# A change to a kernel

A Trainium2 kernel in Tile. Each change is traced through the code before it is run; then its result is given, and at the end why.

## The inputs

From the reference program:

~~~python
kernel_name = 'mk_adj_preln_d4_adj_64_70db6f'
~~~

The reference program's inputs, by name, type and shape:

~~~text
x: float32 [4096, 64]
adj: float32 [4096, 4096]
L0_gnn_intent_embeds: float32 [4096, 32]
L0_gnn_W_sp: float32 [6, 64, 32]
L0_gnn_a_sp: float32 [6, 64]
L0_gnn_W_int: float32 [2, 64, 32]
L0_gnn_a_int: float32 [2, 64]
L0_gnn_W_out: float32 [256, 64]
L0_gnn_a_out: float32 [128]
L1_gnn_r: float32 [1]
L1_gnn_w_att: float32 [128, 1]
L1_gnn_b_att: float32 [1]
L2_gnn_W: float32 [128, 64]
L2_gnn_b: float32 [64]
L3_gnn_weight: float32 [64, 64]
L3_gnn_bias: float32 [64]
~~~

## The kernel

This version passes the check below. Parts that the changes do not touch are left out, as marked.

~~~python
# ... lines 1 to 4 stand in the diff
from concourse import bass_isa, mybir
from concourse.masks import make_identity
from concourse._compat import with_exitstack
F32 = mybir.dt.float32
BF16 = mybir.dt.bfloat16
F16 = mybir.dt.float16
F8 = mybir.dt.float8e4
I32 = mybir.dt.int32
I8 = mybir.dt.int8
I16 = mybir.dt.int16
U8 = mybir.dt.uint8
# ... lines 16 to 18 left out
PSUM = bass.MemoryType.PSUM
DRAM = bass.MemoryType.DRAM
RMAX = bass_isa.ReduceOp.max
P = 128
N = 4096
NB = N // P
D = 64
G = 512
NG = N // G
GB = G // P
JT = 4
NQ = NB // JT
# ... lines 31 to 51 left out
HW = N // 2
NS = HW // G
HB = NB // 2
# ... lines 55 to 58 left out
LO = float(1 << 11)
DVE_STEP = 6
SPREAD = 18.0
# ... lines 62 to 83 left out
):
    nc = tc.nc
    NH, F, O = W_sp.shape[0] + W_int.shape[0], W_sp.shape[1], W_sp.shape[2]
# ... lines 87 to 91 left out
    HO = NH * O
    D1 = D + 1
    cpool = ctx.enter_context(tc.tile_pool(name="const", bufs=1))
    npool = ctx.enter_context(tc.tile_pool(name="nodes", bufs=1))
    spool = ctx.enter_context(tc.tile_pool(name="small", bufs=2))
# ... lines 97 to 99 left out
    ones = cpool.tile([P, P], F32, name="ones")
# ... lines 101 to 120 left out
    def over(col, width):
        return col.unsqueeze(2).to_broadcast([P, col.shape[1], width])
    def small(name, width=NB):
        return spool.tile([P, width], F32, name=name, tag=name)
    def layernorm_relu():
        with tc.tile_pool(name="ln", bufs=1) as wide:
# ... lines 127 to 140 left out
    def transpose_to(dst, src, cols, pool, engine_copy):
        ps = pool.tile([P, G], F32, name="tr", tag="misc")
        for b, s in enumerate(src):
            nc.tensor.transpose(ps[:cols, b * P : (b + 1) * P], s, ident)
        engine_copy(dst, ps[:cols, : len(src) * P])
    def row_of(cols, pool):
        ps = pool.tile([P, G], F32, name="row", tag="misc")
# ... lines 148 to 157 left out
        ps = ps_pool.tile([P, GB, width], F32, name="sumsT", tag="misc")
# ... lines 159 to 213 left out
        lp = l0.enter_context(tc.tile_pool(name="l0", bufs=1))
# ... lines 215 to 237 left out
            ps_acc = ha.enter_context(tc.tile_pool(name="ps_acc", bufs=6, space=PSUM))
# ... lines 239 to 331 left out
                    ps_acc.tile([P, G], F32, name=f"acc{k}", tag="acc") for k in range(NH // 2)
# ... lines 333 to 422 left out
        lp = l1.enter_context(tc.tile_pool(name="l1", bufs=1))
        wide = l1.enter_context(tc.tile_pool(name="l1wide", bufs=2))
        work = l1.enter_context(tc.tile_pool(name="l1work", bufs=3))
        ps_acc = l1.enter_context(tc.tile_pool(name="ps_vacc", bufs=2, space=PSUM))
        ps_dist = l1.enter_context(tc.tile_pool(name="ps_dist", bufs=2, space=PSUM))
        ps = l1.enter_context(tc.tile_pool(name="ps_l1", bufs=2, space=PSUM))
# ... lines 429 to 531 left out
                            pn = ps_dist.tile([P, G], F32, name="pn", tag="pn")
                            nc.tensor.matmul(pn, lhsT=LDn[:, js], rhs=XA[:, gi], start=True, stop=True)
                            pd = ps_dist.tile([P, G], F32, name="pd", tag="pd")
# ... lines 535 to 611 left out
        lp = l2.enter_context(tc.tile_pool(name="l2", bufs=1))
        work = l2.enter_context(tc.tile_pool(name="l2work", bufs=2))
        ps_acc = l2.enter_context(tc.tile_pool(name="ps_nacc", bufs=2, space=PSUM))
        ps = l2.enter_context(tc.tile_pool(name="ps_l2", bufs=3, space=PSUM))
        w2 = lp.tile([2 * D, D], F32, name="w2")
        nc.gpsimd.dma_start(w2, W2)
        b2t = lp.tile([P, D], F32, name="b2t")
# ... lines 619 to 623 left out
            acc = ps_acc.tile([D1, G], F32, name="nacc", tag="nacc")
# ... lines 625 to 636 left out
            cat = work.tile([P, GB, 2 * D], F32, name="cat", tag="cat")
# ... lines 638 to 640 left out
            cT = work.tile([P, G], F32, name="cT", tag="cT")
            transpose_to(cT, [cat[:, b, :] for b in range(GB)], P, ps, nc.scalar.copy)
            pz = ps.tile([P, GB, D], F32, name="pz", tag="misc")
# ... lines 644 to 647 left out
            zt = work.tile([P, GB, D], F32, name="zt", tag="zt")
# ... lines 649 to 652 left out
            sq = work.tile([P, GB, D], F32, name="sq2", tag="sq2")
# ... lines 654 to 663 left out
    with ExitStack() as l3:
        lp = l3.enter_context(tc.tile_pool(name="l3", bufs=1))
        work = l3.enter_context(tc.tile_pool(name="l3work", bufs=3))
        ps_acc = l3.enter_context(tc.tile_pool(name="ps_sacc", bufs=2, space=PSUM))
        ps = l3.enter_context(tc.tile_pool(name="ps_l3", bufs=2, space=PSUM))
# ... lines 669 to 673 left out
        aft = lp.tile([P, P], F32, name="aft")
# ... lines 675 to 683 left out
        after = lp.tile([P, P], BF16, name="after")
# ... lines 685 to 690 left out
        for g in range(NG):
# ... lines 692 to 695 left out
            pz = ps.tile([P, GB, D], F32, name="psup", tag="misc")
# ... lines 697 to 701 left out
        for g in range(NG):
            acc = ps_acc.tile([D, G], F32, name="sacc", tag="sacc")
            later = None
            for q in reversed(range(NQ)):
                at = load_adj(g, q)
                m = work.tile([P, JT, G], BF16, name="m3", tag="m3")
# ... lines 708 to 768 left out
):
    nc = tc.nc
    NH, F, O = W_sp.shape[0] + W_int.shape[0], W_sp.shape[1], W_sp.shape[2]
# ... lines 772 to 776 left out
    HO = NH * O
# ... lines 778 to 781 left out
    cpool = ctx.enter_context(tc.tile_pool(name="const", bufs=1))
    npool = ctx.enter_context(tc.tile_pool(name="nodes", bufs=1))
    spool = ctx.enter_context(tc.tile_pool(name="small", bufs=2))
# ... lines 785 to 787 left out
    ones = cpool.tile([P, P], F32, name="ones")
# ... lines 789 to 791 left out
    def const(value, name):
        t = consts[:, len(const_names) : len(const_names) + 1]
        const_names.append(name)
# ... lines 795 to 803 left out
    x = npool.tile([P, NB, D], F32, name="x")
    halves = [slice(b, b + NB // 2) for b in range(0, NB, NB // 2)]
    def load_x(form="(b p) f -> p b f"):
        for bs in halves:
# ... lines 808 to 814 stand in the diff
            t,
            adjT[q * JT * P : (q + 1) * JT * P, g * G : (g + 1) * G].rearrange(
                "(t p) i -> p t i", p=P
# ... lines 818 to 821 left out
    def in_order():
# ... lines 823 to 825 left out
        start = next(k for k in reversed(range(len(traced))) if traced[k] is mark) + 1
# ... lines 827 to 838 left out
                last[i.engine] = i
    def over(col, width):
        return col.unsqueeze(2).to_broadcast([P, col.shape[1], width])
# ... lines 842 to 854 stand in the diff
    def norm_steps(bs, wide, tag, act=True):
        nb = bs.stop - bs.start
        hb = h[:, bs]
        mean = small("ln_mean", NB // 2)[:, 0:nb]
        nc.vector.tensor_reduce(mean, x[:, bs], AX.X, ALU.add)
        yield False
        nc.vector.tensor_scalar(mean, mean, 1.0 / D, None, ALU.mult)
        nc.vector.tensor_tensor(hb, x[:, bs], over(mean, D), ALU.subtract)
        yield False
        sq = wide.tile([P, nb, D], F32, name="ln_sq", tag=tag)
        if act:
            nc.scalar.activation(sq, hb, AF.Square)
        else:
            nc.vector.tensor_tensor(sq, hb, hb, ALU.mult)
        yield act
        var = small("ln_var", NB // 2)[:, 0:nb]
        nc.vector.tensor_reduce(var, sq, AX.X, ALU.add)
        nc.scalar.activation(var, var, AF.Sqrt, bias=eps_t, scale=1.0 / D)
        yield True
        nc.vector.reciprocal(var, var)
        nc.vector.scalar_tensor_tensor(hb, hb, 0.0, over(var, D), ALU.max, ALU.mult)
        yield False
    def layernorm_relu(pool=None, tag="wide"):
        with ExitStack() as ln:
            wide = pool or ln.enter_context(tc.tile_pool(name="ln", bufs=2))
# ... lines 880 to 882 left out
    def transpose_to(dst, src, cols, pool, engine_copy):
        ps = pool.tile([P, G], F32, name="tr", tag="misc")
        for b, s in enumerate(src):
            nc.tensor.transpose(ps[:cols, b * P : (b + 1) * P], s, ident)
        engine_copy(dst, ps[:cols, : len(src) * P])
    def row_of(cols, pool):
        ps = pool.tile([P, G], F32, name="row", tag="misc")
# ... lines 890 to 899 left out
        ps = ps_pool.tile([P, GB, width], F32, name="sumsT", tag="misc")
# ... lines 901 to 913 left out
    with ExitStack() as l0:
        lp = l0.enter_context(tc.tile_pool(name="l0", bufs=1))
# ... lines 916 to 983 left out
        mask_d = [
            [dram.tile([P, JT, HW], U8, name=f"edges{q}_{hf}") for hf in range(2)]
            for q in range(NQ)
        ]
# ... lines 988 to 1034 left out
        def split_edges(pool, srow, negs, edges, n, step=DVE_STEP, others=True, bufs=2):
# ... lines 1036 to 1164 left out
            rows = spool.tile([P, 1], F32, name="rows")
# ... lines 1166 to 1208 left out
                pzs = [work.tile([P, NB // 2, O], F32, name="pz", tag="pz") for _ in halves]
# ... lines 1210 to 1260 left out
        with ExitStack() as ha:
            hp = ha.enter_context(tc.tile_pool(name="heads", bufs=2))
# ... lines 1263 to 1265 left out
            ps_acc = ha.enter_context(tc.tile_pool(name="ps_acc", bufs=1, space=PSUM))
# ... lines 1267 to 1290 left out
            for hf in range(2):
# ... lines 1292 to 1300 left out
                for hd in range(NH):
# ... lines 1302 to 1320 left out
                    if hf == 0 and hd + 1 < NH:
                        zt = free[hd % 2]
# ... lines 1323 to 1355 left out
                    for j0 in range(0, NB, 2):
# ... lines 1357 to 1362 left out
                        edges = mres[q][:, t0 : t0 + 2, :]
# ... lines 1364 to 1396 left out
                        for i, j in enumerate(range(j0, j0 + 2)):
# ... lines 1398 to 1414 left out
                            if first:
                                with behind(sums):
                                    add_up(
                                        dm,
                                        YD[:, j].rearrange("p c h -> p (c h)"),
                                        lambda k, q=q, j=j: mres[q].bitcast(F8)[
                                            :, j % JT, k * G : (k + 1) * G
# ... lines 1422 to 1425 left out
                        if j0 == 0 and not first:
                            inside([False])
                        if hf == 0 and hd > 0 and j0 % (NB // 2) == 8 and later:
                            transfers_after(B.bitcast(U8)[0:1, 0, 0:4], *later.pop(0))
                        if hf == 0 and first and j0 // 2 < NB // 4:
                            with behind(sums, *done_at):
                                other_products(j0 // 2)
                        if hf == 0 and first and j0 == NB // 2:
                            load_products(zt, hd + 1)
                        if j0 >= (NB // 2 + 4 if first else NB // 2 - 4):
# ... lines 1436 to 1444 stand in the diff
                        nc.vector.tensor_scalar(em4, dsum, 0.0, None, ALU.is_equal)
                        pf = ps.tile([P, GB, NS, NH], F32, name="pf", tag="misc")
                        for b in range(GB):
# ... lines 1448 to 1454 left out
                        for k in range(NS):
# ... lines 1456 to 1460 left out
                        nc.vector.tensor_tensor(
                            fme, fme, emh.unsqueeze(1).to_broadcast([P, NH, HB]), ALU.add
# ... lines 1463 to 1472 left out
                    ev = by_g
# ... lines 1474 to 1478 left out
                    else:
                        nc.scalar.copy(ev[:, 1, :], accB)
                    nc.scalar.copy(ev[:, 2, :], accC)
                    def finish_unit(hf=hf, hd=hd, ev=ev, fme=fme):
                        wh = wn[:, hf * HB : (hf + 1) * HB, hd]
                        num = x.rearrange("p b d -> p (b d)").rearrange("p (b c) -> p b c", b=HB)
                        nm = work.tile([P, HB, O], F32, name="nm", tag="nm")
                        rd = work.tile([P, HB], F32, name="rd", tag="rd", bufs=2)
                        def by_block(s):
                            pt = ps.tile([P, GB, NS, O], F32, name="pt", tag="misc")
                            for b in range(GB):
                                nc.tensor.transpose(
                                    pt[:, b].rearrange("p k o -> p (k o)"),
                                    ev[:, s, b * P : (b + 1) * P],
                                    ident,
                                )
                            return pt
                        def grouped(t):
# ... lines 1497 to 1518 stand in the diff
                        ng = by_g[:, 3].rearrange("p (b o) -> p b o", o=O)
                        nc.scalar.activation(ng, nm, AF.Relu, scale=-1.0)
                        nc.scalar.activation(ng, ng, AF.Exp, scale=-1.0)
                        nc.vector.scalar_tensor_tensor(
                            num[:, :, (hd % 4) * O : (hd % 4 + 1) * O], ng, -1.0, nm, ALU.add, ALU.max
                        )
                        if hd % 4 < 3:
# ... lines 1526 to 1535 stand in the diff
                                    pw[:, b, :],
                                    lhsT=hT[:, b * P : (b + 1) * P],
                                    rhs=rho[:, c, :],
                                    start=True,
                                    stop=True,
                                )
                            ws = who[:, hf * HB + bq * GB : hf * HB + (bq + 1) * GB, :]
                            if c == 0:
# ... lines 1544 to 1551 stand in the diff
        lq = ctx.enter_context(tc.tile_pool(name="l1", bufs=1))
        KX = 8
        KA = D + KX
# ... lines 1555 to 1557 left out
        nc.gpsimd.dma_start(rt, r_in.unsqueeze(0).to_broadcast([P, 1]))
        nc.vector.scalar_tensor_tensor(rabs, rt, -1.0, rt, ALU.mult, ALU.max)
        nc.vector.reciprocal(sqc, rabs)
        nc.vector.tensor_tensor(cc, rt, rt, ALU.mult)
        nc.vector.reciprocal(cc, cc)
# ... lines 1563 to 1592 left out
        MOV = lq.tile([P, N], BF16, name="MOV")
# ... lines 1594 to 1665 left out
        def layer1_sides(bs, ps, aug):
            for b0 in range(bs.start, bs.stop, OB):
                sides = (XC, C_XL, P), (LC, C_XH, P), (XH, C_XH2, KA), (LH, C_XH3, KA)
                for i, (dst, c, cols) in enumerate(sides):
                    pt = ps.tile([P, OB * P], F16, name="trd", tag="misc")
# ... lines 1671 to 1677 left out
        def layer1_scores(work, ps):
# ... lines 1679 to 1690 left out
            rows = work.tile([3 * NB, P], BF16, name="prows", bufs=1)
# ... lines 1692 to 1695 left out
        HO2 = N // 4
        NK = HO2 // G
        OB = HO2 // P
        with ExitStack() as ob:
            hp = ob.enter_context(tc.tile_pool(name="outatt", bufs=1))
            work = ob.enter_context(tc.tile_pool(name="owork", bufs=2))
            ps_acc = ob.enter_context(tc.tile_pool(name="ps_oacc", bufs=6, space=PSUM))
# ... lines 1703 to 1735 left out
            m3 = spool.tile([P, 4], F32, name="m3")
# ... lines 1737 to 1741 left out
            with in_order():
# ... lines 1743 to 1754 left out
                m3 = col_maxs(m3, 4, "omax", hp)
# ... lines 1756 to 1764 left out
                def parts(g, i):
# ... lines 1766 to 1768 left out
                    pz = work.tile([P, NB // 4, D], F32, name="pzo", tag="pzo")
# ... lines 1770 to 1793 left out
                nc.vector.tensor_scalar(
                    wno, who[:, :, D], m3[:, 0:1], EXP_CAP, ALU.add, ALU.min
# ... lines 1796 to 1799 left out
                pss = ps.tile([P, D], F32, name="psso", tag="misc")
                nc.tensor.matmul(pss, lhsT=ones, rhs=wsum, start=True, stop=True)
                mean = hp.tile([P, NK, D], F32, name="omean")
                nc.vector.tensor_scalar(mean[:, 0], pss, Qo, 1.0 / N, ALU.mult, ALU.mult)
# ... lines 1804 to 1808 left out
                nc.scalar.copy(meano[:, :, 0, :], mean)
                nc.vector.tensor_tensor(
                    meano[:, :, 1, :], mean, meano[:, :, 0, :], ALU.subtract
# ... lines 1812 to 1818 stand in the diff
                YC.rearrange("p (n i) s d -> p n i (s d)", i=2)[:, 1::4],
                -1.0,
                None,
                ALU.mult,
            )
            def finish_unit(u, evs):
                evD, evB, evC = evs[0], evs[1 : 1 + NK], evs[1 + NK :]
                w2 = wno[:, u * OB : (u + 1) * OB].rearrange("p (k b) -> p b k", k=NK)
                pd = ps.tile([P, GB, 3, NK], F32, name="pdo", tag="misc")
                for b in range(GB):
                    nc.tensor.matmul(
                        pd[:, b].rearrange("p i k -> p (i k)"),
                        lhsT=evD[:, b * P : (b + 1) * P],
                        rhs=fold_4.rearrange("p i k -> p (i k)"),
                        start=True,
                        stop=True,
                    )
                rd = work.tile([P, GB, NK], F32, name="rdo", tag="rdo")
                dk = work.tile([P, GB, NK], F32, name="dko", tag="dko")
                nc.vector.tensor_scalar(rd, pd[:, :, 2], 0.0, VAL, ALU.is_equal, ALU.mult)
                nc.vector.tensor_tensor(rd, rd, pd[:, :, 2], ALU.add)
                nc.vector.tensor_tensor(dk, pd[:, :, 0], w2, ALU.mult)
                nc.vector.tensor_tensor(dk, dk, pd[:, :, 1], ALU.subtract)
                nc.vector.tensor_tensor(dk, dk, rd, ALU.add)
                nc.vector.tensor_scalar(dk, dk, 1e-30, None, ALU.max)
                nc.vector.reciprocal(dk, dk)
                nc.vector.tensor_scalar(dk, dk, Mo, None, ALU.mult)
                for k in range(NK):
                    nm = work.tile([P, GB, D], F32, name="nmo", tag="nmo")
                    for ev, fold, first in ((evB[k], fold_3, True), (evC[k], fold_1, False)):
                        pn = ps.tile([P, GB, D], F32, name="pno", tag="misc")
                        for b in range(GB):
                            nc.tensor.matmul(
                                pn[:, b, :],
                                lhsT=ev[:, b * P : (b + 1) * P],
                                rhs=fold,
                                start=True,
                                stop=True,
                            )
                        if first:
                            nc.vector.tensor_tensor(nm, pn, over(w2[:, :, k], D), ALU.mult)
                        else:
                            nc.vector.tensor_tensor(nm, nm, pn, ALU.add)
                    nc.vector.tensor_tensor(nm, nm, over(dk[:, :, k], D), ALU.mult)
                    nc.scalar.activation(nm, nm, AF.Tanh)
                    b0 = u * OB + k * GB
                    xg = x[:, b0 : b0 + GB, :]
                    nc.vector.tensor_tensor(xg, xg, nm, ALU.add)
            pending = None
            for u in range(4):
                us = slice(u * HO2, (u + 1) * HO2)
                hs = slice((u % 2) * HO2, (u % 2 + 1) * HO2)
                accB, accC = (
                    [ps_acc.tile([P, G], F32, name="acco", tag="acc") for _ in range(NK)]
# ... lines 1873 to 1875 left out
                for q in range(NQ):
# ... lines 1877 to 1884 left out
                    for t in range(0, JT, 2):
                        j0 = q * JT + t
                        edges = m[:, t : t + 2, :]
# ... lines 1888 to 1925 left out
                    if q == 0 and pending:
                        finish_unit(*pending)
                        beside = layer1_nodes(slice((u - 1) * OB, u * OB), work, aug)
                        pending = None
# ... lines 1930 to 1938 left out
                for k in range(NK):
                    ev = work.tile([P, G], F32, name="evB", tag="evB", bufs=NK)
# ... lines 1941 to 1991 left out
    def pairs_fast(es, VT):
# ... lines 1993 to 2001 left out
        work = es.enter_context(tc.tile_pool(name="pfwork", bufs=2))
# ... lines 2003 to 2006 left out
        edges, sig, far, accs, squares = {}, {}, {}, {}, {}
        with ExitStack() as ss:
            ps_u = ss.enter_context(tc.tile_pool(name="ps_u", bufs=2, space=PSUM))
            ps_l = ss.enter_context(tc.tile_pool(name="ps_l", bufs=2, space=PSUM))
# ... lines 2011 to 2027 left out
                    pl = ps_l.tile([P, G], F32, name="pl", tag="pl")
# ... lines 2029 to 2046 left out
                pu = ps_u.tile([P, G], F32, name="pu", tag="pu")
# ... lines 2048 to 2167 left out
    def finish_steps(bs, VQ, VT, fold_v, pabs, f, f2, kp, pf, ac2, wide, ps):
# ... lines 2169 to 2174 left out
        for g in range(bs.start // GB, bs.stop // GB):
            pt = ps.tile([P, GB, D1], F32, name="pvt", tag="misc")
# ... lines 2177 to 2244 left out
        yield from norm_steps(bs, wide, "fat")
    VALH = float(1 << 12)
    VBITS = 128.0
    def layers_fast(es, wide, *sums):
        HO2 = N // 4
        NK = HO2 // G
        cp = es.enter_context(tc.tile_pool(name="lconst", bufs=1))
        ids = ident.rearrange("p (q c) -> p q c", q=4)
        qsel = cp.tile([P, 4], F32, name="qsel")
        nc.vector.tensor_reduce(qsel, ids, AX.X, ALU.add)
        bsel = cp.tile([P, NB], F32, name="bsel")
        nc.vector.tensor_reduce(bsel, ids.rearrange("p q c -> p c q"), AX.X, ALU.add)
        fold_h = cp.tile([P, D], F32, name="fold_h")
# ... lines 2258 to 2271 stand in the diff
        nc.gpsimd.dma_start(b3t, b3.unsqueeze(0).to_broadcast([P, D]))
        sel = lp.tile([P, NB * O], BF16, name="sel")
        nc.gpsimd.memset(sel, 0.0)
        nc.gpsimd.memset(sel[:, :: O + 1], 1.0)
        HH, SS = (
            t.rearrange("p (b s d) -> p b s d", s=2, d=D)
            for t in (XA_all.bitcast(F16)[:, 0:N], XA_all.bitcast(F16)[:, N:])
        )
        aft = lp.tile([P, P], F32, name="aftf")
        nc.gpsimd.affine_select(
            out=aft,
            in_=ones,
            pattern=[[-1, P]],
            compare_op=ALU.is_gt,
            fill=0.0,
# ... lines 2287 to 2293 stand in the diff
            hs = wide.tile([P, QB, D], F32, name="hs", tag="fat")
            nc.scalar.activation(HH[:, bs, 0, :], h[:, bs], AF.Copy, scale=VALH)
            yield True
            ready.append(
                nc.vector.scalar_tensor_tensor(
                    hs, h[:, bs], VALH, HH[:, bs, 0, :], ALU.mult, ALU.subtract
                )
            )
            nc.scalar.activation(HH[:, bs, 1, :], hs, AF.Copy, scale=LO)
        quarters = [nodes(slice(b, b + QB)) for b in range(0, NB, QB)]
        with in_order():
            for quarter, after in zip(quarters, quarters[1:] + [iter(())]):
                most = 7
                for wait in quarter:
                    for _ in range(min(2, most) if wait else 0):
                        next(after, None)
                        most -= 1
        def not_before_nodes():
            return tc.issue_after(ready[-1].ins)
        with not_before_nodes():
            lat = lp.tile([P, P], BF16, name="lat")
            nc.vector.memset(lat, 0.0)
# ... lines 2316 to 2321 stand in the diff
                tri, ident, MAX_NEIGH * VBITS, aft, ALU.mult, ALU.add
            )
            blk = LD_all.bitcast(BF16)[:, 0 : NB * P].rearrange("p (b c) -> p b c", c=P)
            nc.vector.tensor_scalar(blk, over(bsel, P), -VBITS, None, ALU.mult)
            wsq = lp.tile([D, D], F32, name="wsq3")
            nc.vector.tensor_tensor(wsq, w3, w3, ALU.mult)
            pm3 = ps.tile([P, D], F32, name="pm3", tag="misc")
            nc.tensor.matmul(pm3, lhsT=ones[0:D, :], rhs=wsq, start=True, stop=True)
# ... lines 2330 to 2333 left out
            Q3 = lp.tile([P, 1], F32, name="Q3")
            nc.vector.reciprocal(Q3, M3)
            nc.vector.tensor_scalar(w3, w3, Q3[0:D], VAL, ALU.mult, ALU.mult)
# ... lines 2337 to 2443 stand in the diff
            pvs = {ik: ps_v.tile([P, G], F32, name="pv", tag="pv") for ik in both}
            for i, k in both:
                r = ((u + i) % 2 * NK + k) * O
                nc.tensor.matmul(
                    pvs[i, k],
                    lhsT=blk[r : r + O, j0 + i, :],
                    rhs=(late, late_x)[i][r : r + O, u // 2, :],
                    start=True,
                    stop=False,
                )
            for i, k in both:
# ... lines 2455 to 2470 stand in the diff
            return w
        def add_up(u, j0, w):
            if j0 == 0:
                accs[u] = [ps_acc.tile([P, G], F32, name="sacc", tag="sacc") for _ in range(NK)]
            for i, j in enumerate(range(j0, j0 + 2)):
                for k in range(NK):
                    nc.tensor.matmul(
                        accs[u][k],
                        lhsT=SS[:, j].rearrange("p s d -> p (s d)"),
# ... lines 2480 to 2483 left out
            if j0 + 2 < NB:
                return None
            ev = work.tile([P, NK, G], F32, name="ev3", tag="ev3")
            for k, acc in enumerate(accs.pop(u)):
                (nc.vector.tensor_copy if k else nc.scalar.copy)(ev[:, k, :], acc)
            return u, ev
        def bring(u, ev):
            for k in range(NK):
                b0 = (u * NK + k) * GB
                pn = ps.tile([P, GB, D], F32, name="pn3", tag="misc")
                for b in range(GB):
                    nc.tensor.matmul(
                        pn[:, b, :],
                        lhsT=ev[:, k, b * P : (b + 1) * P],
# ... lines 2498 to 2502 left out
                nc.vector.tensor_tensor(og, pn, x[:, b0 : b0 + GB, :], ALU.add)
                nc.sync.dma_start(
                    out[b0 * P : (b0 + GB) * P, :].rearrange("(b p) f -> p b f", p=P), og
                )
# ... lines 2507 to 2523 stand in the diff
                ready, last = done, (u, j0, w)
            nc.vector.tensor_reduce(bad[:, 0:1], bad, AX.X, ALU.add)
            bring(*add_up(*last))
        assert next(todo, None) is None
    with tc.If(general == 0):
        with ExitStack() as es:
            vp = es.enter_context(tc.tile_pool(name="vq", bufs=1))
            wide = es.enter_context(tc.tile_pool(name="finwide", bufs=2))
            VT = vp.tile([P, N], F32, name="VT")
# ... lines 2533 to 2584 left out
def kernel(**inputs):
# ... lines 2586 to 2592 left out
    for name in _INS:
# ... lines 2594 to 2596 left out
        args.append(nc.dram_tensor(f"in_{name}_dram", a.shape, _mybir.dt.from_np(a.dtype), kind="ExternalInput").ap())
    for i, (shape, dtype) in enumerate(_OUTS):
        dt = _mybir.dt.from_np(_np.dtype(dtype))
        args.append(nc.dram_tensor(f"out_{i}_dram", shape, dt, kind="ExternalOutput").ap())
# ... lines 2601 to 2605 left out
~~~

## The check

Each version is built for the chip and then run in the instruction-level simulator with its race detector on. The run must end, and the outputs must be finite and agree with the reference within bounds. A version can fail by a data race, a semaphore race, a deadlock, NaN or inf, wrong values, a read of memory that it has not written, or a refusal by the build. The simulator fills memory that was never written with NaN and refuses most reads of bytes that still belong to an earlier tile. Tile gives a tile its slot at its first write; tiles of one tag take their slots in the order in which the code first writes them, while other ready work may be reordered; a deadlock over slots is found when the kernel is built. The race detector takes semaphore waits and drains, with what follows from them, as order. Queue order serves between TensorE's matmuls and transposes, except in the row-tile case below; on another engine it does not order a compute instruction's write after an earlier compute instruction's read, whatever the distance. It also counts as data races, when nothing orders them, two engines on one PSUM bank and 32-partition quadrant, reads included; two matmuls from different row tiles of one tiling mode into one bank and quadrant; and two Pool instructions in which different Q7 cores both read or both write the same 16 partitions, the cores being counted from each operand's start partition. A wait on an engine's compute instruction covers its earlier compute instructions. Most reads of SBUF or PSUM bytes last written under another tensor's name are refused, padding included.

## Change 1, to the kernel above

~~~diff
--- before.py
+++ after.py
@@ -1,4 +1,5 @@
 import math
+from itertools import zip_longest
 from contextlib import ExitStack, contextmanager
 import concourse.bass as bass
 import concourse.tile as tile
@@ -808,7 +809,7 @@
             nc.sync.dma_start(x[:, bs], x_in.rearrange(form, p=P)[:, bs])
     load_x("(p b) f -> p b f")
     h = npool.tile([P, NB, D], F32, name="h")
-    bad = npool.tile([P, 2 * NB + 2], F32, name="bad")
+    bad = npool.tile([P, 2 * NB + 2 + NB // 2], F32, name="bad")
     def load_adj(apool, g, q):
         t = apool.tile([P, JT, G], F32, name="adj", tag="adj")
         nc.sync.dma_start(
@@ -842,13 +843,13 @@
     def load_rows(pool, c):
         raw = pool.tile([P, HW], F32, name="raw", tag="raw", bufs=2)
         nc.sync.dma_start(raw, adjT[c % NB * P : (c % NB + 1) * P, c // NB * HW : (c // NB + 1) * HW])
-        return raw, c
+        return raw
+    def check_rows(raw, at):
+        nc.vector.scalar_tensor_tensor(
+            raw, raw, 0.0, raw, ALU.is_gt, ALU.not_equal, accum_out=bad[:, at : at + 1]
+        )
     def count_odd(pool, c):
-        check_rows(*load_rows(pool, c))
-    def check_rows(raw, c):
-        nc.vector.scalar_tensor_tensor(
-            raw, raw, 0.0, raw, ALU.is_gt, ALU.not_equal, accum_out=bad[:, c : c + 1]
-        )
+        check_rows(load_rows(pool, c), c)
     todo = iter(range(2 * NB))
     def small(name, width=NB):
         return spool.tile([P, width], F32, name=name, tag=name)
@@ -1436,9 +1437,8 @@
                             with behind(*done_at):
                                 for _ in range(2 if first else 1):
                                     next(coming, None)
-                        if j0 == 2 and pending:
-                            pending()
-                            pending = None
+                        if j0 >= 2 and pending:
+                            next(pending, None)
                     if first:
                         dsum = by_g[:, 3]
                         nc.scalar.copy(dsum, dm)
@@ -1497,22 +1497,23 @@
                             return t.rearrange("p (k b) -> p b k", b=GB)
                         nmg = nm.rearrange("p (k b) o -> p b k o", b=GB)
                         whg = grouped(wh)
-                        pt = by_block(0)
+                        pt, pt1 = by_block(0), by_block(1)
                         rd2 = work.tile([P, HB], F32, name="rd2", tag="rd2")
                         nc.vector.tensor_reduce(grouped(rd), pt[:, :, :, 0:3], AX.X, ALU.add)
                         nc.vector.tensor_reduce(grouped(rd2), pt[:, :, :, 3:6], AX.X, ALU.add)
+                        nc.vector.tensor_tensor(
+                            nmg, pt1, whg.unsqueeze(3).to_broadcast([P, GB, NS, O]), ALU.mult
+                        )
+                        yield
+                        pt = by_block(2)
                         nc.vector.tensor_tensor(rd, rd, wh, ALU.mult)
                         nc.vector.tensor_tensor(rd, rd, rd2, ALU.subtract)
                         nc.vector.tensor_tensor(rd, rd, fme[:, hd], ALU.add)
                         nc.vector.tensor_scalar(rd, rd, 1e-30, None, ALU.max)
                         nc.vector.reciprocal(rd, rd)
                         nc.vector.tensor_scalar(rd, rd, Mh[:, hd : hd + 1], None, ALU.mult)
-                        pt = by_block(1)
-                        nc.vector.tensor_tensor(
-                            nmg, pt, whg.unsqueeze(3).to_broadcast([P, GB, NS, O]), ALU.mult
-                        )
-                        pt = by_block(2)
                         nc.vector.tensor_tensor(nmg, nmg, pt, ALU.add)
+                        yield
                         nc.vector.tensor_tensor(
                             nm, nm, rd.unsqueeze(2).to_broadcast([P, HB, O]), ALU.mult
                         )
@@ -1526,10 +1527,12 @@
                             return
                         c = hd // 4
                         for bq in range(NS):
+                            yield
                             hT = by_g[:, 3]
                             transpose_to(
                                 hT, [num[:, bq * GB + b, :] for b in range(GB)], P, ps, nc.scalar.copy
                             )
+                            yield
                             pw = ps.tile([P, GB, D + 2], F32, name="pwho", tag="misc")
                             for b in range(GB):
                                 nc.tensor.matmul(
@@ -1544,8 +1547,9 @@
                                 nc.vector.tensor_copy(ws, pw)
                             else:
                                 nc.vector.tensor_tensor(ws, ws, pw, ALU.add)
-                    pending = finish_unit
-            pending()
+                    pending = finish_unit()
+            for _ in pending:
+                pass
         ea.close()
         load_x()
         l0.close()
@@ -1812,7 +1816,7 @@
                 )
                 sp = spool.tile([P, 1], F32, name="spo")
                 nc.vector.tensor_tensor(sp, m3[:, 0:1], m3[:, 1:2], ALU.add)
-                nc.vector.tensor_scalar(bad[:, 2 * NB + 1 :], sp, SPREAD, None, ALU.is_gt)
+                nc.vector.tensor_scalar(bad[:, 2 * NB + 1 : 2 * NB + 2], sp, SPREAD, None, ALU.is_gt)
             YCn = hp.tile([P, NB // 8, 2, 2 * D], F16, name="YCn")
             prepared = nc.vector.tensor_scalar(
                 YCn,
@@ -2258,14 +2262,20 @@
         nc.vector.scalar_tensor_tensor(
             fold_h, ident[:, D:], 1.0 / LO, ident[:, 0:D], ALU.mult, ALU.add
         )
-        cnt16 = cp.tile([P, 2, G], BF16, name="cnt16")
+        cnt16 = cp.tile([P, G], BF16, name="cnt16")
         ps = es.enter_context(tc.tile_pool(name="ps_l23", bufs=2, space=PSUM))
         lp = es.enter_context(tc.tile_pool(name="l2f", bufs=1))
         work = es.enter_context(tc.tile_pool(name="l2fwork", bufs=2))
-        w2 = lp.tile([2 * D, D], F32, name="w2f")
-        nc.gpsimd.dma_start(w2, W2)
-        b2t = lp.tile([P, D], F32, name="b2f")
-        nc.gpsimd.dma_start(b2t, b2.unsqueeze(0).to_broadcast([P, D]))
+        w2 = lp.tile([D + 1, 2 * D], F32, name="w2f")
+        nc.gpsimd.memset(w2[D : D + 1, :], 0.0)
+        nc.gpsimd.dma_start(w2[0:D, 0:D], W2[0:D, :])
+        nc.gpsimd.dma_start(w2[0:D, D:], W2[D : 2 * D, :])
+        nc.gpsimd.dma_start(w2[D : D + 1, 0:D], b2.unsqueeze(0))
+        w2e = lp.tile([P, D], F32, name="w2e")
+        for i, unit in enumerate((1.0 / VALH, 1.0 / (LO * VALH))):
+            half = w2e[i * D : (i + 1) * D, :]
+            nc.gpsimd.dma_start(half, W2[D : 2 * D, :])
+            nc.gpsimd.tensor_scalar(half, half, unit, None, ALU.mult)
         w3 = lp.tile([D, D], F32, name="w3f")
         nc.gpsimd.dma_start(w3, W3)
         b3t = lp.tile([P, D], F32, name="b3f")
@@ -2287,7 +2297,7 @@
             base=0,
             channel_multiplier=1,
         )
-        ready, valued = [], []
+        ready = []
         QB = NB // 4
         def nodes(bs):
             yield from finish_steps(bs, *sums, wide, ps)
@@ -2316,6 +2326,10 @@
             for q in range(4):
                 qs = slice(q * O, (q + 1) * O)
                 nc.vector.tensor_copy(lat[qs, qs], aft[qs, qs])
+            lat_all = lp.tile([P, O], BF16, name="lat_all")
+            for q in range(4):
+                qs = slice(q * O, (q + 1) * O)
+                nc.vector.tensor_copy(lat_all[qs], aft[qs, qs])
             nc.vector.tensor_scalar(aft, aft, -VBITS, None, ALU.mult)
             tri = lp.tile([P, P], BF16, name="tri")
             nc.vector.scalar_tensor_tensor(
@@ -2337,107 +2351,181 @@
             fold_3 = lp.tile([P, D], F32, name="fold_3f")
             nc.vector.tensor_scalar(fold_3, fold_h, M3, 2.0**27 / VAL, ALU.mult, ALU.mult)
         late, late_x = (lp.tile([P, 2, G], BF16, name=n) for n in ("late", "late_x"))
+        hT2 = lp.tile([D + 1, N], F32, name="hT2")
+        nc.gpsimd.memset(hT2[D : D + 1, :], 1.0)
+        for b0 in range(0, NB, GB):
+            transpose_to(
+                hT2[0:D, b0 * P : (b0 + GB) * P],
+                [h[:, b, :] for b in range(b0, b0 + GB)],
+                D,
+                ps,
+                nc.scalar.copy,
+            )
         def layer2_group(b0, part, deg):
             bs = slice(b0, b0 + GB)
-            hg = h[:, bs, :]
-            pn = ps.tile([P, GB, D], F32, name="pnf", tag="misc")
+            pz = ps.tile([P, GB, 2 * D], F32, name="pz", tag="misc")
             for b in range(GB):
+                c = (b0 + b) * P
                 nc.tensor.matmul(
-                    pn[:, b, :], lhsT=part[:, b * P : (b + 1) * P], rhs=fold_h, start=True, stop=True
-                )
-            cat = work.tile([P, GB, 2 * D], F32, name="cat", tag="cat")
-            nc.gpsimd.tensor_copy(cat[:, :, 0:D], hg)
-            nc.vector.scalar_tensor_tensor(cat[:, :, D:], pn, 1.0 / VALH, hg, ALU.mult, ALU.add)
-            nc.vector.tensor_tensor(cat[:, :, D:], cat[:, :, D:], over(deg, D), ALU.mult)
-            cT = work.tile([P, G], F32, name="cT", tag="cT")
-            transpose_to(cT, [cat[:, b, :] for b in range(GB)], P, ps, nc.scalar.copy)
-            pz = ps.tile([P, GB, D], F32, name="pz", tag="misc")
-            for b in range(GB):
+                    pz[:, b, :], lhsT=hT2[:, c : c + P], rhs=w2, start=True, stop=False
+                )
                 nc.tensor.matmul(
-                    pz[:, b, :], lhsT=cT[:, b * P : (b + 1) * P], rhs=w2, start=True, stop=True
-                )
+                    pz[:, b, D:],
+                    lhsT=part[:, b * P : (b + 1) * P],
+                    rhs=w2e,
+                    start=False,
+                    stop=True,
+                )
+            yield
             zt = work.tile([P, GB, D], F32, name="zt", tag="zt")
-            nc.vector.tensor_tensor(zt, pz, b2t.unsqueeze(1).to_broadcast([P, GB, D]), ALU.add)
+            nc.vector.tensor_tensor(zt, pz[:, :, D:], over(deg, D), ALU.mult)
+            nc.vector.tensor_tensor(zt, zt, pz[:, :, 0:D], ALU.add)
             nc.scalar.activation(zt, zt, AF.Relu)
             sq = work.tile([P, GB, D], F32, name="sq2", tag="sq2")
             nc.scalar.activation(sq, zt, AF.Square)
+            yield
             nrm = small("nrm", GB)
             nc.vector.tensor_reduce(nrm, sq, AX.X, ALU.add)
             nc.vector.tensor_scalar(nrm, nrm, 1e-24, None, ALU.max)
             nc.scalar.activation(nrm, nrm, AF.Sqrt)
+            yield
             nc.vector.reciprocal(nrm, nrm)
             nc.vector.tensor_tensor(zt, zt, over(nrm, D), ALU.mult)
             xg = x[:, bs, :]
             nc.vector.tensor_tensor(xg, xg, zt, ALU.add)
-            for _ in norm_steps(bs, work, "sq2"):
-                pass
+            yield
+            for wait in norm_steps(bs, work, "sq2"):
+                if wait:
+                    yield
             hT = work.tile([D, G], F32, name="hT3", tag="hT3")
             transpose_to(hT, [h[:, b, :] for b in range(b0, b0 + GB)], D, ps, nc.scalar.copy)
+            yield
             pu = ps.tile([P, GB, D], F32, name="psup", tag="misc")
             for b in range(GB):
                 nc.tensor.matmul(
                     pu[:, b, :], lhsT=hT[:, b * P : (b + 1) * P], rhs=w3, start=True, stop=True
                 )
             nc.scalar.copy(SS[:, bs, 0, :], pu)
+            yield
             lo = work.tile([P, GB, D], F32, name="lo3", tag="lo3")
-            valued.append(nc.vector.tensor_tensor(lo, pu, SS[:, bs, 0, :], ALU.subtract))
+            nc.vector.tensor_tensor(lo, pu, SS[:, bs, 0, :], ALU.subtract)
             nc.scalar.activation(SS[:, bs, 1, :], lo, AF.Copy, scale=LO)
             nc.gpsimd.tensor_tensor(xg, xg, b3t.unsqueeze(1).to_broadcast([P, GB, D]), ALU.add)
+        def rows_of_edges(width):
+            m = work.tile([P, JT * HW], U8, name="m2", tag="m2", bufs=3)
+            return m.rearrange("p (t i) -> p t i", i=width)
+        def in_turn(one, other):
+            for _ in zip_longest(one, other):
+                pass
+        def in_turn_all(*groups):
+            for pair in zip(groups[::2], groups[1::2]):
+                in_turn(*pair)
+        def rank_rows(pl, hf):
+            nc.vector.tensor_scalar(late[:, hf], pl, VBITS, None, ALU.min)
+            for lo, hi in ((slice(0, D), slice(D, P)), (slice(D, P), slice(0, D))):
+                nc.vector.tensor_scalar(late_x[lo, hf], pl[hi], VBITS, None, ALU.min)
         with tc.tile_pool(name="ps_nacc", bufs=6, space=PSUM) as ps_acc:
-            for hf in range(2):
-                accs = [ps_acc.tile([P, G], F32, name="nacc", tag="nacc") for _ in range(NS)]
-                dc = ps_acc.tile([P, G], F32, name="dc", tag="nacc")
+            accs = [ps_acc.tile([P, G], F32, name="nacc", tag="nacc") for _ in range(NS)]
+            dc = ps_acc.tile([P, G], F32, name="dc", tag="nacc")
+            for q in range(NQ):
+                m = rows_of_edges(HW)
+                nc.sync.dma_start(m, mask_d[q][0])
+                m8 = m.bitcast(F8)
+                for t in range(JT):
+                    j = q * JT + t
+                    for k in range(NS):
+                        nc.tensor.matmul(
+                            accs[k],
+                            lhsT=HH[:, j].rearrange("p s d -> p (s d)"),
+                            rhs=m8[:, t, k * G : (k + 1) * G],
+                            start=(j == 0),
+                            stop=(j == NB - 1),
+                        )
+                for t in range(JT):
+                    j = q * JT + t
+                    for k in range(NS):
+                        nc.tensor.matmul(
+                            dc[k * O : (k + 1) * O, :],
+                            lhsT=sel[:, j * O : (j + 1) * O],
+                            rhs=m8[:, t, k * G : (k + 1) * G],
+                            start=(j == 0),
+                            stop=(j == NB - 1),
+                        )
+            cf = work.tile([P, G], F32, name="cf", tag="cf")
+            nc.vector.tensor_copy(cf, dc)
+            nc.gpsimd.tensor_copy(cnt16, cf)
+            ev = [work.tile([P, G], F32, name="ev2", tag="ev2", bufs=NS) for _ in range(NS)]
+            for k in range(NS):
+                (nc.vector.tensor_copy if k % 2 else nc.scalar.copy)(ev[k], accs[k])
+            pl = ps.tile([P, G], F32, name="plate", tag="misc")
+            nc.tensor.matmul(pl, lhsT=lat, rhs=cnt16, start=True, stop=True)
+            rank_rows(pl, 0)
+            pd = ps.tile([P, GB, NS], F32, name="pdeg", tag="misc")
+            for b in range(GB):
+                nc.tensor.matmul(
+                    pd[:, b], lhsT=cf[:, b * P : (b + 1) * P], rhs=qsel, start=True, stop=True
+                )
+            deg = work.tile([P, NS, GB], F32, name="degf", tag="degf")
+            nc.vector.tensor_scalar(deg.rearrange("p q b -> p b q"), pd, 1.0, 1.0, ALU.add, ALU.max)
+            nc.vector.reciprocal(deg, deg)
+            in_turn_all(*(layer2_group(g * GB, ev[g], deg[:, g, :]) for g in range(NS)))
+            pl = ps_acc.tile([P, G], F32, name="plate1", tag="nacc")
+            def segment(k):
+                acc, dc = (ps_acc.tile([P, G], F32, name=n, tag="nacc") for n in ("nacc", "dc"))
+                m8 = [rows_of_edges(G).bitcast(F8) for _ in range(2)]
                 for q in range(NQ):
-                    m = work.tile([P, JT, HW], U8, name="m2", tag="m2", bufs=3)
-                    nc.sync.dma_start(m, mask_d[q][hf])
-                    m8 = m.bitcast(F8)
-                    for t in range(JT):
-                        j = q * JT + t
-                        for k in range(NS):
-                            nc.tensor.matmul(
-                                accs[k],
-                                lhsT=HH[:, j].rearrange("p s d -> p (s d)"),
-                                rhs=m8[:, t, k * G : (k + 1) * G],
-                                start=(j == 0),
-                                stop=(j == NB - 1),
-                            )
-                    for t in range(JT):
-                        j = q * JT + t
-                        for k in range(NS):
-                            nc.tensor.matmul(
-                                dc[k * O : (k + 1) * O, :],
-                                lhsT=sel[:, j * O : (j + 1) * O],
-                                rhs=m8[:, t, k * G : (k + 1) * G],
-                                start=(j == 0),
-                                stop=(j == NB - 1),
-                            )
+                    t = q * JT % HB
+                    nc.sync.dma_start(
+                        m8[q * JT // HB][:, t : t + JT],
+                        mask_d[q][1][:, :, k * G : (k + 1) * G].bitcast(F8),
+                    )
+                for j in range(NB):
+                    nc.tensor.matmul(
+                        acc,
+                        lhsT=HH[:, j].rearrange("p s d -> p (s d)"),
+                        rhs=m8[j // HB][:, j % HB],
+                        start=(j == 0),
+                        stop=(j == NB - 1),
+                    )
+                for j in range(NB):
+                    r = j % NS
+                    nc.tensor.matmul(
+                        dc[r * O : (r + 1) * O, :],
+                        lhsT=sel[:, j * O : (j + 1) * O],
+                        rhs=m8[j // HB][:, j % HB],
+                        start=(j < NS),
+                        stop=(j >= NB - NS),
+                    )
                 cf = work.tile([P, G], F32, name="cf", tag="cf")
                 nc.vector.tensor_copy(cf, dc)
-                nc.gpsimd.tensor_copy(cnt16[:, hf], cf)
-                ev = work.tile([P, NS, G], F32, name="ev2", tag="ev2", bufs=1)
-                for k in range(NS):
-                    (nc.vector.tensor_copy if k % 2 else nc.scalar.copy)(ev[:, k, :], accs[k])
-                pd = ps.tile([P, GB, NS], F32, name="pdeg", tag="misc")
+                c16 = work.tile([P, G], BF16, name="c16", tag="c16")
+                nc.gpsimd.tensor_copy(c16, cf)
+                ev = work.tile([P, G], F32, name="ev2", tag="ev2", bufs=NS)
+                nc.scalar.copy(ev, acc)
+                nc.tensor.matmul(
+                    pl[k * O : (k + 1) * O, :], lhsT=lat_all, rhs=c16, start=True, stop=True
+                )
+                pd = ps.tile([P, GB], F32, name="pdeg1", tag="misc")
                 for b in range(GB):
                     nc.tensor.matmul(
-                        pd[:, b], lhsT=cf[:, b * P : (b + 1) * P], rhs=qsel, start=True, stop=True
-                    )
-                deg = work.tile([P, NS, GB], F32, name="degf", tag="degf")
-                nc.vector.tensor_scalar(
-                    deg.rearrange("p q b -> p b q"), pd, 1.0, 1.0, ALU.add, ALU.max
-                )
+                        pd[:, b : b + 1],
+                        lhsT=cf[:, b * P : (b + 1) * P],
+                        rhs=ones[:, 0:1],
+                        start=True,
+                        stop=True,
+                    )
+                deg = small("deg1", GB)
+                nc.vector.tensor_scalar(deg, pd, 1.0, 1.0, ALU.add, ALU.max)
                 nc.vector.reciprocal(deg, deg)
-                for g in range(NS):
-                    layer2_group(hf * HB + g * GB, ev[:, g, :], deg[:, g, :])
-                pl = ps.tile([P, G], F32, name="plate", tag="misc")
-                nc.tensor.matmul(pl, lhsT=lat, rhs=cnt16[:, hf], start=True, stop=True)
-                nc.vector.tensor_scalar(late[:, hf], pl, VBITS, None, ALU.min)
-                for lo, hi in ((slice(0, D), slice(D, P)), (slice(D, P), slice(0, D))):
-                    nc.vector.tensor_scalar(late_x[lo, hf], pl[hi], VBITS, None, ALU.min)
+                return layer2_group(HB + k * GB, ev, deg)
+            for k in range(0, NS, 2):
+                in_turn(segment(k), segment(k + 1))
+            rank_rows(pl, 1)
         ps_acc = es.enter_context(tc.tile_pool(name="ps_sacc", bufs=2, space=PSUM))
         ps_v = es.enter_context(tc.tile_pool(name="ps_v", bufs=4, space=PSUM))
         PAIRS = NB // 2
-        rows = load_rows(work, next(todo))
+        c = next(todo)
+        rows = load_rows(work, c)
         edges, accs, last, ready = None, {}, None, None
         both = [(i, k) for i in range(2) for k in range(NK)]
         def ranks(u, j0):
@@ -2455,16 +2543,16 @@
                 nc.tensor.matmul(
                     pvs[i, k],
                     lhsT=tri,
-                    rhs=edges[:, j0 % JT + i, k * G : (k + 1) * G].bitcast(F8),
+                    rhs=edges[:, j0 % (2 * JT) + i, k * G : (k + 1) * G].bitcast(F8),
                     start=False,
                     stop=True,
                 )
             return pvs
-        def clamp(pvs, alone):
+        def clamp(pvs, most):
             w = work.tile([P, 2, HO2], I16, name="w3b", tag="w3b")
             for i, k in both:
                 wk = w[:, i, k * G : (k + 1) * G]
-                if k or alone:
+                if k or most and i:
                     nc.scalar.activation(wk, pvs[i, k], AF.Relu)
                 else:
                     nc.vector.tensor_scalar(wk, pvs[i, k], 0.0, None, ALU.max)
@@ -2507,17 +2595,25 @@
         with in_order():
             for n in range(4 * PAIRS):
                 u, j0 = n // PAIRS, n % PAIRS * 2
-                if j0 % JT == 0:
-                    q, c = j0 // JT, u % 2 * HO2
-                    edges = work.tile([P, JT, HO2], U8, name="m3", tag="m3", bufs=3)
-                    nc.sync.dma_start(edges, mask_d[q][u // 2][:, :, c : c + HO2])
+                if j0 % (2 * JT) == 0:
+                    q, at = j0 // JT, u % 2 * HO2
+                    edges = rows_of_edges(HO2)
+                    for i in range(2):
+                        nc.sync.dma_start(
+                            edges[:, i * JT : (i + 1) * JT],
+                            mask_d[q + i][u // 2][:, :, at : at + HO2],
+                        )
                 pvs = ranks(u, j0)
-                w = clamp(pvs, n % 4 == 2)
-                if n % 4 == 2:
-                    check_rows(*rows)
-                    rows = (next(todo, None),)
-                    if rows[0] is not None:
-                        rows = load_rows(work, rows[0])
+                checks = n % 2
+                w = clamp(pvs, checks)
+                if checks:
+                    if n % 4 == 1:
+                        check_rows(rows[:, 0 : HW // 2], c)
+                    else:
+                        check_rows(rows[:, HW // 2 :], 2 * NB + 2 + n // 4)
+                        c = next(todo, None)
+                        if c is not None:
+                            rows = load_rows(work, c)
                 done = add_up(*last) if last else None
                 if ready:
                     bring(*ready)
~~~

### Trace

**Step 1. The hunks.**
- Import `zip_longest`. `bad` grows from 66 to 82 columns.
- `load_rows` returns only `raw`; `check_rows(raw, at)` takes a column.
- `finish_unit` becomes a generator advanced by `next(pending, None)` at each `j0 >= 2`; `pt1` is a second PSUM tile; yields are added.
- The spread flag writes `bad[:, 65:66]` only.
- `cnt16` is halved. `w2` becomes [65, 128] with a bias row; `w2e` is new; `b2t` is gone.
- `valued` is dropped. `lat_all` and `hT2` [65, 4096] are added.
- `layer2_group` is a generator with an accumulated `pz`. The second half runs per `segment`, with `plate1` in tag `nacc` and edges in tag `m2`.
- The last loop takes edges eight blocks at a time and checks half rows on odd `n`; `clamp` splits work differently.

**Step 2. `bad`.** Is each of the 82 columns written before `tensor_reduce(bad[:, 0:1], bad, ...)`? For n=1, `check_rows(rows[:, 0:1024], c)` writes column c. For n=3, column 2*32+2+0=66 is written; for n=63, column 66+15=81, the last one. The narrowed slice `2 * NB + 1 : 2 * NB + 2` keeps the spread flag off these columns. The `next(todo)` calls here are one before the loop and sixteen inside (n=3, 7, ..., 63), the last returning None if sixteen items remain. The old code took its items at n=2, 6, ..., 62, the same number, so `assert next(todo, None) is None` sees the same iterator. The writer of column 64 is left out.

**Step 3. `finish_unit`, the number of steps.** For hd%4==3 the yields are 2 + 4*2 = 10, so eleven `next` calls end it. j0 runs 2, 4, ..., 30, fifteen calls, so it ends at j0=22. The new unit is stored after the j0 loop, so none is lost, and `for _ in pending` drains the last before `load_x()`. `hf, hd, ev, fme` are default arguments, bound at the `def`. `by_g` is a closure, and its definition is left out. Its part 3 is scratch, and the head's own writer, `dsum = by_g[:, 3]` under `if first`, comes after the j0 loop, when the unit is finished. `ev` parts are rewritten only after that loop as well.

**Step 4. `pt, pt1`.** Can the two `misc` tiles block each other? `pt` is read by two reduces that need nothing from `pt1`; even one slot would only make `pt1` wait for them. The second `pt` is written and read within the second step. `rd` and `nm` live across yields, but only the next unit writes those tags, later. No cycle arises.

**Step 5. The algebra of `layer2_group`.** The old form was [h, (pn/VALH + h)*deg] @ W2 + b2. Now `hT2` row 64 is 1 and `w2` row 64 is [b2, 0], so `pz[:, :, 0:D]` is h@W2a + b2. `pz[:, :, D:]` is h@W2b plus `part` times `w2e`. `part` rows 0-63 are the high part and rows 64-127 the low part times LO; units 1/VALH and 1/(LO*VALH) match `fold_h`/VALH. Multiplying by `deg` afterwards commutes with the product. `hT2` is copied from h before any `norm_steps` of `layer2_group` rewrites h.

**Step 6. Accumulation bits in `pz`.** [128, 4, 128] fp32 is 2 KiB, one bank. For b=0, `start=True` writes columns 0-127 and sets their bits; `start=False` on columns 64-127 adds. For b=1, `start=True` clears the bank's bits but not its data, as the Trainium skill (PSUM) states, and b=0 is already complete. For b=3 it is the same. Could b=1's start move before b=0's add, which waits for `ev`? That would turn the add into an overwrite. TensorE pairs on one bank of a tile keep queue order, and both use the full row tile (K=65 and K=128), so the traced order stands. No matmul that writes the columns 0:D has `stop=True`; `last_mm` has no effect on the chip, and the read waits for the matmuls, but how the simulator takes this is left open here.

**Step 7. `segment`.** It contains no yield, so `segment(0)` and `segment(1)` run whole, and only the returned generators alternate. In `dc`, r=j%4: j=0..3 start quadrants 0..3, j=28..31 stop them; all 128 rows are written. Row 32r+j holds block j's counts where j%4==r, and zero elsewhere. `lat_all` stacks the 32x32 triangle four times, so `pl[32k+c]` sums blocks later than c, the layout `lat` gave. It is copied before `aft` is scaled by -VBITS. `ones[:, 0:1]` sums all rows for the degree. Each `pl` write starts its own quadrant.

**Step 8. Slots of `nacc` (6 bufs).** First half: 4 accumulators plus `dc`. Then acc and dc of segment 0, `plate1` at its first matmul, acc and dc of segment 1. At most `plate1` plus four are live in a pair, and each accumulator's evacuation precedes the next pair. PSUM is 2+6 banks, and later 2+2+4. `misc` with 2 bufs holds both groups' `pz`, later both `pu`; each is read by its own next step before another `misc` tile is asked for. `zt`, `hT3`, `lo3`, `sq2` and `nrm` hold one live tile per group, two in all. `ev2` has four.

**Step 9. Edge rows.** `m2` is 8192 bytes: [4,2048], [16,512] or [8,1024]. In `segment`, q=0 fills m8[0] rows 0-3, q=3 rows 12-15, q=7 m8[1] rows 12-15; every byte is written. In the last loop j0=0, 8, 16, 24 give q=0, 2, 4, 6 and `mask_d[q + i]` up to 7; index `j0 % 8 + i` is at most 7. Three slots suffice, since PE releases the old tile.

**Step 10. Space.** `hT2` adds 16 KiB and `c16` 2 KiB; `m3` (12), `cat` (4), `cT` (4) and half of `cnt16` (1) go. `ev2` stays 8 KiB. The total does not grow.

**Step 11. Pool at partition 64.** `memset(w2[D : D + 1, :])`, `memset(hT2[D : D + 1, :])` and the second `w2e` half start at 64, so core 0 serves partitions 64-79. No other printed Pool compute instruction reads or writes those bytes: `w2`'s data comes by DMA, `hT2`'s other rows by ScalarE, and each `half` is touched once, in place. If the detector compared partitions without bytes, `memset(sel, 0.0)`, whose core 4 writes 64-79, would meet the second half with no printed wait. That reading is a possible race.

**Step 12. `clamp`.** On odd n three of the four go to ScalarE, each reading its own `pv` bank. `rank_rows` reads `pl` as before.

**Step 13. Weighing.** No certain fault is found. The riskiest accesses are the `start=False` add into `pz[:, b, D:]`, closed by TensorE order inside one bank, and the Pool instructions starting at partition 64, for which no wait is printed. The forecast is a pass, with a data race as the main alternative.

Verdict before the run: it passes the check (chance of passing: 66 in 100).

### Result

The version passed the check.

## Why change 1 passed

A near version read memory that it had not written, or went out of bounds:

~~~text
RuntimeError: Attempt to read data for sbuf tensor bad_89 (id: 12) accessed memory that's partially uninitialized
~~~

From that version to this one:

~~~diff
--- before.py
+++ after.py
@@ -810,5 +810,5 @@
     load_x("(p b) f -> p b f")
     h = npool.tile([P, NB, D], F32, name="h")
-    bad = npool.tile([P, 3 * NB + 2], F32, name="bad")
+    bad = npool.tile([P, 2 * NB + 2 + NB // 2], F32, name="bad")
     def load_adj(apool, g, q):
         t = apool.tile([P, JT, G], F32, name="adj", tag="adj")
@@ -2525,6 +2525,6 @@
         ps_v = es.enter_context(tc.tile_pool(name="ps_v", bufs=4, space=PSUM))
         PAIRS = NB // 2
-        rows = load_rows(work, next(todo))
-        at = 2 * NB + 2
+        c = next(todo)
+        rows = load_rows(work, c)
         edges, accs, last, ready = None, {}, None, None
         both = [(i, k) for i in range(2) for k in range(NK)]
@@ -2597,10 +2597,10 @@
                 u, j0 = n // PAIRS, n % PAIRS * 2
                 if j0 % (2 * JT) == 0:
-                    q, c = j0 // JT, u % 2 * HO2
+                    q, at = j0 // JT, u % 2 * HO2
                     edges = rows_of_edges(HO2)
                     for i in range(2):
                         nc.sync.dma_start(
                             edges[:, i * JT : (i + 1) * JT],
-                            mask_d[q + i][u // 2][:, :, c : c + HO2],
+                            mask_d[q + i][u // 2][:, :, at : at + HO2],
                         )
                 pvs = ranks(u, j0)
@@ -2608,8 +2608,11 @@
                 w = clamp(pvs, checks)
                 if checks:
-                    c = n % 4 // 2 * (HW // 2)
-                    check_rows(rows[:, c : c + HW // 2], at + n // 2)
-                    if c and n + 1 < 4 * PAIRS:
-                        rows = load_rows(work, next(todo))
+                    if n % 4 == 1:
+                        check_rows(rows[:, 0 : HW // 2], c)
+                    else:
+                        check_rows(rows[:, HW // 2 :], 2 * NB + 2 + n // 4)
+                        c = next(todo, None)
+                        if c is not None:
+                            rows = load_rows(work, c)
                 done = add_up(*last) if last else None
                 if ready:
~~~

The easiest place to break was `bad`. `nc.vector.tensor_reduce(bad[:, 0:1], bad, AX.X, ALU.add)` reads the whole tile, and the last loop now checks each pair of half rows with two calls, so both a work item's own column and an extra column need a writer. For n%4==1, `check_rows(rows[:, 0 : HW // 2], c)` writes column c, taken from `todo`. For n%4==3, `2 * NB + 2 + n // 4` gives 66 at n=3 and 81 at n=63, the last column of `2 * NB + 2 + NB // 2` = 82.

The near version made `bad` 98 wide and in its last loop wrote only `at + n // 2` with `at = 2 * NB + 2`, that is 66 to 97. It drew 16 items (one before the loop, 15 at n=3 to 59) but wrote none of their columns, so the reduce met unwritten bytes. Its message names `bad_89` and "partially uninitialized". The instruction is not named; the reduce is the likely reader. The rule, that unwritten memory may as a rule not be read, comes from the check and the message.

In `pz`, queue order keeps each `start=False` add ahead of the next block's `start=True`.

On a chip. No chip run of this version is shown, and a pass in the simulator leaves that open.

The trace in hindsight. Step 2 decided the case: it counted columns 66 to 81 and saw that the first half still goes to column c, which is exactly what the near version lost. Its coverage of the lower columns rests on left-out lines, since the earlier `todo` items and the writer of column 64 are not printed; the run settles that they are written. Step 3 leans on the left-out definition of `by_g`. Step 11's possible race, between Pool instructions on the same partitions but different bytes, did not come true: no race was reported at these places, and since the check counts such pairs by partitions, an unprinted wait is the likely reason. Recounts agree: 11 `next` calls ending at j0=22, `pz` of 2048 bytes, three of four clamps on ScalarE at odd n.

To carry over. When a change splits checks that each fill one column of a tile later reduced whole, list every column with its writer, including the work items' old columns, and compare with the tile's width.
